# A change to a kernel

A Trainium2 kernel in raw Bass. Each change is traced through the code before it is run; then its result is given, and at the end why.

## The kernel

This version passes the check below. Parts that the changes do not touch are left out, as marked.

~~~python
import concourse.bass as bass
from concourse import mybir
from contextlib import ExitStack
def gated_attention_moe(nc, x, ctx_in, g_xattn, g_ffn, router_w, experts_bias, w1, w3, w2, sw1, sw3, sw2, out):
    fp32 = mybir.dt.float32
    bf16 = mybir.dt.bfloat16
    i32 = mybir.dt.int32
    ALU = mybir.AluOpType
    ACT = mybir.ActivationFunctionType
    X = mybir.AxisListType.X
    P = 128
    B, S, D = x.shape
    NH = 16
    HD = D // NH
    E, _, H = w1.shape
    HC = H // P
    K = 2
    T = 8
    CHUNK = T * P
    CHUNKS = B * S // CHUNK
    TOKEN_WORDS = CHUNK * D
    SCALE = float(HD) ** -0.5
    EPS = 1e-5
    NEG = -1e30
    ROUTED = K * T + E - 1
    HEAD = 3
    TAIL = ROUTED - HEAD
    BLOCKS = ROUTED + T
    FIRST = T + HEAD
    CAND = E * T
    SPARE = E - 1
    REGION = (CAND + SPARE) * P
    XR, YR = 6, 4
    XSLOTS = [len(range(j, ROUTED, XR)) for j in range(XR)]
    SLOTS = [len(range(j, ROUTED, YR)) for j in range(YR)]
    TURN, DOWN = 2, 3
    AHEAD = 2
    FETCH = 5
    LEAD = 12
    GATHERED = 7
    WIDTH = [(NH - g) * HD for g in range(NH)]
    START = [T * sum(WIDTH[:g]) for g in range(NH)]
    PAIRS = T * sum(WIDTH)
    POOL_DIAGS = [g for g in range(NH) if g in (1, 3, 5, 7, 9, 11, 13, 15)]
    DVE_DIAGS = [g for g in range(NH) if g not in POOL_DIAGS]
    PV_COST = 1.2
    QK_AFTER = 2
    def diagonal(g):
        return T * WIDTH[g] / 960 + .06
    FINISH = [("att", "dve", 1, 1.2), ("x1", "dve", 2, 1.3), ("ln2a", "dve", 3, 2.2), ("ln2b0", "act", 6, 0),
              ("ln2b1", "act", 7, 0), ("turn0", "pe", 7, .5), ("turned0", "act", 7, 0), ("turn1", "pe", 8, .5),
              ("turned1", "act", 8, 0), ("logit", "pe", 9, .3), ("top1", "dve", 10, 1.7), ("top2", "dve", 11, 1.7),
              ("rank", "pe", 12, .5), ("pos", "dve", 13, 1.9), ("seq", "pe", 14, .1), ("hit", "dve", 15, .5),
              ("table", "pe", 16, .1), ("tab", "dve", 17, .2)]
    ATTEND = [(("score", g), diagonal(g), 0) for g in DVE_DIAGS + POOL_DIAGS]
    ATTEND += [((name, half), 1.15, 0) for name in ("max", "sub") for half in range(2)]
    ATTEND += [("exp", 0, 0), ("ln1a", 2.2, 0), (("sum", 0), 1.4, 0), (("sum", 1), 1.4, 0)]
    for g in range(NH):
        ATTEND += [(("pv", g), diagonal(g), PV_COST * diagonal(g))]
        if QK_AFTER <= g < QK_AFTER + len(DVE_DIAGS):
            early = DVE_DIAGS[g - QK_AFTER]
            ATTEND += [(("qk", early), diagonal(early), 0)]
    NEXT = ["ln1a"] + [("qk", g) for g in DVE_DIAGS]
    FINISH_DVE = [name for name, engine, _, _ in FINISH if engine == "dve"] + ["share"]
    FINISH_PE = [name for name, engine, _, _ in FINISH if engine == "pe"]
    ATTEND_UNITS = [name for name, _, _ in ATTEND if name != "exp"]
    COMBINE = [(("comb", t), 1.1) for t in range(0, T, 2)]
    def places(blocks, lead, finishes, attends, nexts, combines):
        blocks = [("", 0, 0)] * lead + blocks
        steps = len(blocks) + DOWN if blocks else 1
        at = {}
        spare_dve = [.35 * (lead <= k < len(blocks)) + .27 * (0 <= k - DOWN < len(blocks) and blocks[k - DOWN][0] == "s")
                     for k in range(steps)]
        spare_pe = [.86 * (lead <= k < len(blocks)) + .22 * (lead <= k - TURN < len(blocks)) + .43 * (lead <= k - DOWN < len(blocks)) +
                    .11 * is_routed(blocks, k + AHEAD) for k in range(steps)]
        for name, engine, turn, cost in FINISH if finishes else []:
            turn = min(turn, steps - 1)
            at[name] = turn
            if engine == "dve":
                spare_dve[turn] += cost
            elif engine == "pe":
                spare_pe[turn] += cost
        for n, (name, cost) in enumerate(COMBINE if combines else []):
            at[name] = min(TAIL + GATHERED + 2 * n, steps - 1)
            spare_dve[at[name]] += cost
        if attends:
            for pace in range(100, 10000, 5):
                k, place, dve, pe = 0, {}, 0.0, 0.0
                units = [u for u in ATTEND if nexts or u[0] not in NEXT]
                for name, cd, cp in units:
                    first = place["ln1a"] + 4 if name[0] == "qk" else at["ln2b1"] if name == "ln1a" and finishes else 0
                    while k < min(first, steps - 1) or max(dve + spare_dve[k] + cd / 2, pe + spare_pe[k] + cp / 2) > pace / 100:
                        dve = max(dve + spare_dve[k] - pace / 100, 0.0)
                        pe = max(pe + spare_pe[k] - pace / 100, 0.0)
                        k += 1
                        if k >= steps:
                            break
                    if k >= steps:
                        break
                    place[name] = k
                    dve += cd
                    pe += cp
                if len(place) == len(units):
                    break
            at.update(place)
            if nexts:
                at["ln1b0"] = min(at["ln1a"] + 2, steps - 1)
                at["ln1b1"] = min(at["ln1a"] + 3, steps - 1)
        if finishes:
            at["dexp"] = max(at["exp"], at["top2"]) if attends else at["pos"]
            at["share"] = max(at["dexp"] + 1, at["pos"]) if steps > 1 else 0
        return at
    def blocks_of(m, full=True):
        tail = [("r", 2, r) for r in range(HEAD, ROUTED)] if full else []
        head = ROUTED if m == CHUNKS else HEAD
        return tail + [("s", 1, t) for t in range(T)] + [("r", 1, r) for r in range(head)]
    def is_routed(blocks, k):
        return 0 <= k < len(blocks) and blocks[k][0] == "r"
    def copies(blocks, k):
        return 0 <= k - TURN < len(blocks) or is_routed(blocks, k + AHEAD)
    def copies_of(blocks):
        return sum(copies(blocks, k) for k in range(-AHEAD, len(blocks) + TURN))
    class Step:
        def __init__(self, i, h):
            self.i, self.h = i, h
            self.m = 2 * i + h
            m = self.m
            self.fixed = isinstance(m, int)
            early = self.fixed and m < 2
            self.attends = not self.fixed or m < CHUNKS
            self.blocks = [] if self.fixed and m in (-1, 0, CHUNKS + 1) else blocks_of(m if self.fixed else 2, not early)
            self.steps = len(self.blocks) + DOWN if self.blocks else 1
            self.combines = not early
            self.finishes = not self.fixed or 1 <= m <= CHUNKS
            self.nexts = not self.fixed or m < CHUNKS - 1
            self.lead = LEAD if self.fixed and m == 1 else 0
            self.at = places(self.blocks, self.lead, self.finishes, self.attends, self.nexts,
                             self.combines and not (self.fixed and m > CHUNKS))
            self.norm1 = 0 if self.fixed and m < 0 else 2 * m + 1
            self.buf1 = 0 if self.fixed and m < 0 else 1
            self.norm2 = 2 * m if self.attends else 2 * m - 1
            self.buf2 = 0 if self.attends else 1
            self.n0 = 0 if early else FIRST + (m - 2) * BLOCKS
            self.r0 = 0 if early else HEAD + (m - 2) * ROUTED
            self.s0 = 0 if early else (m - 1) * T
            self.c0 = 0 if early else copies_of(blocks_of(1, False)) + (m - 2) * copies_of(blocks_of(2))
        def units(self, k, names):
            return [u for u in names if self.at.get(u) == k]
        def chunk(self, back):
            return self.m - back
        def parity(self, back):
            return (self.h - back) % 2
        def order(self, back):
            return self.i + (self.h - back - self.parity(back)) // 2
        def copies_through(self, k):
            return self.c0 + sum(copies(self.blocks, j) for j in range(-AHEAD, k + 1))
        def routed_before(self, k):
            return self.r0 + sum(b[0] == "r" for b in self.blocks[:k])
        def shared_before(self, k):
            return self.s0 + sum(b[0] == "s" for b in self.blocks[:k])
    def need(eng, sem, count):
        if not isinstance(count, int) or count > 0:
            eng.wait_ge(sem, count)
    x_f = x.rearrange("b s d -> (b s d)")
    c_f = ctx_in.rearrange("b s d -> (b s d)")
    o_f = out.rearrange("b s d -> (b s d)")
    rows_in = nc.dram_tensor("rows_in", [2 * REGION, D], fp32, kind="Internal").ap()
    rows_out = nc.dram_tensor("rows_out", [2 * REGION, D], fp32, kind="Internal").ap()
    def tokens(flat, at):
        return flat[bass.ds(at, TOKEN_WORDS)].rearrange("(p t d) -> p t d", p=P, t=T)
    stack = ExitStack()
    with stack:
        def sb(name, shape, dt=fp32):
            return stack.enter_context(nc.sbuf_tensor(name, shape, dt))
        def pb(name, shape):
            return stack.enter_context(nc.psum_tensor(name, shape, fp32))
        def sem(name):
            return stack.enter_context(nc.semaphore(name))
        w13 = sb("w13", [P, E + 1, 2 * H])
        w2s = sb("w2s", [P, E + 1, HC * D])
        rw = sb("rw", [E, D])
        rwT = sb("rwT", [P, E])
        bias = sb("bias", [P, E])
        rev = sb("rev", [P, E])
        region = sb("region", [P, 2, E])
        ident = sb("ident", [P, P])
        below = sb("below", [P, P], bf16)
        ones = sb("ones", [P, P], bf16)
        mhalf = sb("mhalf", [P, T])
        eps = sb("eps", [P, T])
        zero = sb("zero", [P, K * T])
        pause = sb("pause", [P, 1])
        pause2 = sb("pause2", [P, 1])
        pause3 = sb("pause3", [P, 1])
        hold = sb("hold", [P, 1])
        num = sb("num", [P, ROUTED])
        owner = sb("owner", [P, E])
        fills = sb("fills", [P, 1])
        cand = sb("cand", [P, 2], bf16)
        candf = sb("candf", [P, 2])
        empty = sb("empty", [P, D])
        gate = sb("gate", [P, 2])
        tg = sb("tg", [P, 2])
        xt = sb("xt", [P, 2, T, D])
        ct = sb("ct", [P, 2, T, D])
        stats = sb("stats", [P, T, 6])
        mv = sb("mv", [P, T, 2])
        ve = sb("ve", [P, T])
        nmean = sb("nmean", [P, T])
        rstd = sb("rstd", [P, 2, T])
        shift = sb("shift", [P, 2, T])
        minus = sb("minus", [P, T])
        xn1 = sb("xn1", [P, T, D])
        prod = sb("prod", [P, PAIRS])
        pv = sb("pv", [P, PAIRS])
        sc = sb("sc", [P, T, NH, NH])
        ex = sb("ex", [P, T, NH, NH])
        mx = sb("mx", [P, T, NH])
        sm = sb("sm", [P, T, NH])
        rs = sb("rs", [P, T, NH])
        att = sb("att", [P, T, D])
        x1 = sb("x1", [P, 2, T, D])
        xn2 = sb("xn2", [P, T, D])
        xnT = sb("xnT", [P, T, P])
        lg = sb("lg", [P, T, E])
        lg2 = sb("lg2", [P, T, E])
# ... lines 227 to 262 left out
        LOGIT = ps_l[:, 0:T * E].rearrange("p (t e) -> p t e", t=T)
        RANK = ps_l[:, T * E:2 * T * E].rearrange("p (t e) -> p t e", t=T)
        COUNT = ps_l[:, 2 * T * E:2 * T * E + E]
        SEQ = ps_l[:, 2 * T * E + E:2 * T * E + E + 1]
        TABLE = ps_l[0:1, 256:256 + 2 * ROUTED]
        names = ("small w cst ident0 ident gates tanh rwt rwtc fill in0 in1 stats mv ve rstd nm shift xn qkp qkd pause pause2 "
                 "score mx sub exp sum rs pv o att x1 xnt xntc logit route d dexp cw mask rank pos posi used "
                 "seqp hit tabp tab sc0 sc1 gu sil eo et y xt turned yev sh part comb out hold pause3").split()
        s = {n: sem("s_" + n) for n in names}
# ... lines 272 to 276 left out
        def diag(buf, g):
            return buf[:, START[g]:START[g] + T * WIDTH[g]]
        def tiled(ap, n):
            return ap.rearrange("p (t w) -> p t w", t=n)
        def paired(ap):
            return ap.rearrange("p (t q d) -> p t q d", t=T, d=HD)
        def by_head(ap):
            return ap.rearrange("p t (q d) -> p t q d", d=HD)
        block = stack.enter_context(nc.Block())
        @block.sync
        def _(sp):
            def load(at, h):
                sp.dma_start(xt[:, h], tokens(x_f, at)).then_inc(s_in[h], 16)
                sp.dma_start(ct[:, h], tokens(c_f, at)).then_inc(s_in[h], 16)
            load(0, 0)
            sp.dma_start(rw[:], router_w).then_inc(s["small"], 16)
# ... lines 293 to 309 left out
            def known(*counts):
                return [c if isinstance(c, int) else sp.to_reg(c) for c in counts]
            def step(st, more):
                blocks = st.blocks
                rows = {}
                def fetch(k):
# ... lines 316 to 319 left out
                    made, scattered, turned = known(chunk + 1 if st.fixed else 1, 16 * K * T * (st.order(back) + 1),
                                                    ROUTED * chunk + (r - XR + 1 if r >= XR else 0) + 1)
                    if r == 0 and st.fixed:
                        sp.wait_ge(s["tab"], made)
                    row = sp.value_load(table[0:1, par, r:r + 1], min_val=0, max_val=CAND + SPARE - 1)
# ... lines 325 to 328 left out
                def store(k):
# ... lines 330 to 336 left out
                    if r == 0:
                        need(sp, s["comb"], combined)
                    if r == ROUTED - 1 and not st.fixed:
                        sp.wait_ge(s["tab"], made_next)
                    sp.dma_start(rows_out[bass.ds(row, P), :], yr[:, j]).then_inc(s_ys[par][j], 16)
                for k in range(FETCH):
                    if k < len(blocks):
                        fetch(k)
                for k in range(st.steps):
                    if k == (0 if st.lead else 3) and more:
                        at = (st.m + 1) * TOKEN_WORDS
                        done, = known(st.m)
                        sp.wait_ge(s["x1"], done)
                        load(at, st.parity(1))
                    if k + FETCH < len(blocks):
                        fetch(k + FETCH)
                    if 0 <= k - DOWN < len(blocks):
                        store(k - DOWN)
            step(Step(0, 1), True)
# ... lines 356 to 362 left out
        def _(pool):
# ... lines 364 to 383 left out
            nc.gpsimd.affine_select(out=ident[:], in_=ident[:], compare_op=ALU.not_equal, fill=1.0, base=0,
                                    pattern=[[-1, P]], channel_multiplier=1).then_inc(s["ident"], 1)
            nc.gpsimd.affine_select(out=below[:], in_=below[:], compare_op=ALU.is_ge, fill=0.0, base=-1,
                                    pattern=[[1, P]], channel_multiplier=-1).then_inc(s["ident"], 1)
            nc.gpsimd.affine_select(out=owner[:], in_=owner[:], compare_op=ALU.is_ge, fill=0.0, base=0,
                                    pattern=[[-T, E]], channel_multiplier=1).then_inc(s["ident"], 1)
            pool.wait_ge(s["ident"], 3)
            nc.gpsimd.affine_select(out=owner[:], in_=owner[:], compare_op=ALU.is_ge, fill=0.0, base=T - 1,
                                    pattern=[[T, E]], channel_multiplier=-1).then_inc(s["ident"], 1)
            pool.wait_ge(s["cst"], 11)
            def inv_std(n, buf):
                pool.wait_ge(s["mv"], T * (n + 1))
                need(pool, s["shift"], n)
                need(pool, s["xn"], T * (n - 1))
                nc.gpsimd.tensor_tensor(ve[:], mv[:, :, 1], eps[:], ALU.add).then_inc(s["ve"], 1)
                nc.gpsimd.tensor_tensor(nmean[:], mv[:, :, 0], minus[:], ALU.mult).then_inc(s["nm"], 1)
                pool.wait_ge(s["ve"], n + 1)
                nc.gpsimd.tensor_tensor(rstd[:, buf], ve[:], mhalf[:], ALU.pow).then_inc(s["rstd"], 1)
                pool.wait_ge(s["nm"], n + 1)
                pool.wait_ge(s["rstd"], n + 1)
                nc.gpsimd.tensor_tensor(shift[:, buf], nmean[:], rstd[:, buf], ALU.mult).then_inc(s["shift"], 1)
            def products(st, diags):
                m = st.m
                if diags[0] == POOL_DIAGS[0]:
                    pool.wait_ge(s["xn"], T * (2 * m if not st.fixed or m > 0 else 1))
                    need(pool, s["score"], NH * m)
                for g in diags:
                    nc.gpsimd.tensor_tensor(tiled(diag(prod, g), T), xn1[:, :, g * HD:],
                                            ct[:, st.h, :, 0:WIDTH[g]], ALU.mult).then_inc(s["qkp"], 1)
            def scatter(st):
                par, c = st.parity(1), st.chunk(1)
                if st.fixed and c == 0:
                    pool.wait_ge(s["fill"], 32)
                pool.wait_ge(s["pos"], c + 1)
                pool.wait_ge(s["comb"], T * (c - 1) + 1) if not isinstance(c, int) or c > 0 else None
                pool.wait_ge(s["xt"], ROUTED * (c - 1) + 1) if not isinstance(c, int) or c > 0 else None
                nc.gpsimd.tensor_tensor(idx[:, par], pos[:], zeroi[:], ALU.add).then_inc(s["posi"], 1)
                pool.wait_ge(s["posi"], c + 1)
                nc.gpsimd.tensor_tensor(pause[:], zero[:, 0:1], zero[:, 1:2], ALU.add).then_inc(s["pause"], 1)
                for k in range(K):
                    for t in range(T):
                        pool.indirect_dma_start(
                            rows_in, bass.IndirectOffsetOnAxis(ap=idx[:, par, k * T + t:k * T + t + 1], axis=0),
                            xn2[:, t], None).then_inc(s_sc[par], 16)
            def gather(st):
                par, c = st.parity(2), st.chunk(2)
                pool.wait_ge(s["out"], 16 * (c + 1))
                for j in range(YR):
                    pool.wait_ge(s_ys[par][j], 16 * SLOTS[j] * (st.order(2) + 1))
                if st.fixed:
                    pool.wait_ge(s["pause2"], c)
                nc.gpsimd.tensor_tensor(pause2[:], zero[:, 0:1], zero[:, 1:2], ALU.add).then_inc(s["pause2"], 1)
                for t in range(T):
                    for k, dst in ((0, ya), (1, yb)):
                        pool.indirect_dma_start(
                            dst[:, t], None, rows_out,
                            bass.IndirectOffsetOnAxis(ap=idx[:, par, k * T + t:k * T + t + 1], axis=0))\
                            .then_inc(s_ga[t], 16)
            def step(st):
                if st.attends:
                    products(st, POOL_DIAGS[:2])
                if st.finishes:
                    inv_std(st.norm2, st.buf2)
                if st.attends:
                    products(st, POOL_DIAGS[2:])
                if st.nexts:
                    inv_std(st.norm1, st.buf1)
                if st.finishes:
                    scatter(st)
                if st.combines:
                    gather(st)
            inv_std(0, 0)
            step(Step(0, 0))
            step(Step(0, 1))
            with pool.Fori(1, CHUNKS // 2 - 1) as i:
                for h in range(2):
                    step(Step(i, h))
            step(Step(CHUNKS // 2 - 1, 0))
            step(Step(CHUNKS // 2 - 1, 1))
            step(Step(CHUNKS // 2, 0))
            step(Step(CHUNKS // 2, 1))
        @block.vector
        def _(dve):
            nc.vector.memset(sc[:], NEG).then_inc(s["route"], 1)
            nc.vector.memset(seq[:], 0.0).then_inc(s["comb"], 1)
            dve.wait_ge(s["cst"], 11)
            dve.wait_ge(s["ident"], 4)
            dve.wait_ge(s["comb"], 1)
            nc.vector.tensor_tensor(cnt[:], owner[:], rev[:], ALU.mult).then_inc(s["route"], 1)
            dve.wait_ge(s["route"], 2)
            nc.vector.reduce_sum(cnt1[:], cnt[:], X).then_inc(s["route"], 1)
            dve.wait_ge(s["route"], 3)
            nc.vector.tensor_scalar(candf[:, 1:2], cnt1[:], -1.0, float(E), ALU.mult, ALU.add).then_inc(s["route"], 1)
            dve.wait_ge(s["route"], 4)
            nc.vector.tensor_copy(cand[:], candf[:]).then_inc(s["route"], 1)
            nc.vector.tensor_scalar(usedf[:], candf[:, 1:2], float(-T * P), None, ALU.mult).then_inc(s["route"], 1)
            dve.wait_ge(s["route"], 6)
            nc.vector.scalar_tensor_tensor(fills[:], candf[:, 0:1], float(P), usedf[:], ALU.mult, ALU.add)\
                .then_inc(s["route"], 1)
            nc.vector.reduce_sum(cnt1[:], owner[:], X).then_inc(s["route"], 1)
            dve.wait_ge(s["route"], 8)
            nc.vector.scalar_tensor_tensor(usedf[:], fills[:], 1.0, cnt1[:], ALU.add, ALU.mult).then_inc(s["route"], 1)
            dve.wait_ge(s["route"], 9)
            nc.vector.tensor_scalar(fills[:], usedf[:], -1.0, None, ALU.add).then_inc(s["route"], 1)
            dve.wait_ge(s["route"], 10)
            R0 = 10
            dve.wait_ge(s["tanh"], 1)
            dve.wait_ge(s["small"], 32)
            def norm_stats(src, n):
                for t in range(T):
                    nc.vector.bn_stats(stats[:, t, :], src[:, t, :]).then_inc(s["stats"], 1)
                dve.wait_ge(s["stats"], T * (n + 1))
                need(dve, s["shift"], n)
                nc.vector.memset(hold[:], 0.0).then_inc(s["hold"], 1)
                for t in range(T):
                    nc.vector.bn_aggr(mv[:, t, :], stats[:, t, :]).then_inc(s["mv"], 1)
            def over_e(ap):
                return ap.unsqueeze(2).broadcast_to([P, T, E])
            LINKS = 20
            def attend(st, unit):
                m, h = st.m, st.h
                ch = ct[:, h]
                nh = st.parity(-1)
                name, g = unit if isinstance(unit, tuple) else (unit, None)
                part = slice(g * T // 2, (g + 1) * T // 2) if name in ("max", "sub", "sum") else None
                if name == "ln1a":
                    dve.wait_ge(s_in[nh], 32 * (st.order(-1) + 1))
                    norm_stats(xt[:, nh], st.norm1)
                elif name == "qk":
                    if g == DVE_DIAGS[0]:
                        dve.wait_ge(s["xn"], T * (st.norm1 + 1))
                    nc.vector.tensor_tensor(tiled(diag(prod, g), T), xn1[:, :, g * HD:], ct[:, nh, :, 0:WIDTH[g]],
                                            ALU.mult).then_inc(s["qkd"], 1)
                elif name == "score":
                    if g in DVE_DIAGS:
                        dve.wait_ge(s["qkd"], len(DVE_DIAGS) * m + DVE_DIAGS.index(g) + 1)
                    else:
                        dve.wait_ge(s["qkp"], len(POOL_DIAGS) * m + POOL_DIAGS.index(g) + 1)
                    nc.vector.tensor_reduce(sc[:, :, g:NH, g], paired(diag(prod, g)), X, ALU.add).then_inc(s["score"], 1)
                elif name == "max":
                    dve.wait_ge(s["score"], NH * (m + 1))
                    nc.vector.reduce_max(mx[:, part], sc[:, part], X).then_inc(s["mx"], 1)
                elif name == "sub":
                    dve.wait_ge(s["mx"], 2 * m + g + 1)
                    nc.vector.tensor_tensor(ex[:, part], sc[:, part], mx[:, part].unsqueeze(3).broadcast_to([P, T // 2, NH, NH]),
                                            ALU.subtract).then_inc(s["sub"], 1)
                elif name == "sum":
                    dve.wait_ge(s["exp"], 2 * m + g + 1)
                    nc.vector.reduce_sum(sm[:, part], ex[:, part], X).then_inc(s["sum"], 1)
                    dve.wait_ge(s["sum"], 2 * m + g + 1)
                    nc.vector.reciprocal(rs[:, part], sm[:, part]).then_inc(s["rs"], 1)
                elif name == "pv":
                    if g == 0:
                        need(dve, s["o"], m)
                        dve.wait_ge(s["exp"], 2 * m + 2)
                    nc.vector.tensor_tensor(paired(diag(pv, g)), by_head(ch)[:, :, 0:NH - g, :],
                                            ex[:, :, g:NH, g].unsqueeze(3).broadcast_to([P, T, NH - g, HD]),
                                            ALU.mult).then_inc(s["pv"], 1)
            def finish(st, unit):
                c, h = st.chunk(1), st.parity(1)
                base = R0 + LINKS * c
                def link(ins, n):
                    ins.then_inc(s["route"], 1)
                    dve.wait_ge(s["route"], base + n)
                def top(k, src):
                    link(nc.vector.reduce_max(m12[:, k], src[:], X), 2 + 6 * k)
                    link(nc.vector.tensor_tensor(eq[:], src[:], over_e(m12[:, k]), ALU.is_equal), 3 + 6 * k)
                    link(nc.vector.tensor_tensor(key[:], eq[:], rev[:].unsqueeze(1).broadcast_to([P, T, E]), ALU.mult), 4 + 6 * k)
                    link(nc.vector.reduce_max(kk[:, k], key[:], X), 5 + 6 * k)
                    link(nc.vector.tensor_tensor(oh[:, k], key[:], over_e(kk[:, k]), ALU.is_equal), 6 + 6 * k)
                if unit == "att":
                    dve.wait_ge(s["rs"], 2 * c + 2)
                    dve.wait_ge(s["o"], c + 1)
                    nc.vector.tensor_tensor(by_head(att[:]), by_head(ps_o[:]),
                                            rs[:].unsqueeze(3).broadcast_to([P, T, NH, HD]), ALU.mult).then_inc(s["att"], 1)
                elif unit == "x1":
                    dve.wait_ge(s["att"], c + 1)
                    nc.vector.scalar_tensor_tensor(x1[:, h], att[:], tg[:, 0:1], xt[:, h], ALU.mult, ALU.add)\
                        .then_inc(s["x1"], 1)
                elif unit == "ln2a":
                    dve.wait_ge(s["x1"], c + 1)
                    nc.vector.memset(hold[:], 0.0).then_inc(s["hold"], 1)
                    norm_stats(x1[:, h], st.norm2)
                elif unit == "top1":
                    dve.wait_ge(s["logit"], c + 1)
                    link(nc.vector.tensor_tensor(lg[:], LOGIT, bias[:].unsqueeze(1).broadcast_to([P, T, E]), ALU.add), 1)
                    top(0, lg)
                elif unit == "top2":
                    link(nc.vector.scalar_tensor_tensor(lg2[:], oh[:, 0], NEG, lg[:], ALU.mult, ALU.add), 7)
                    top(1, lg2)
                    nc.vector.tensor_tensor(mask[:], oh[:, 0], oh[:, 1], ALU.add).then_inc(s["mask"], 1)
                    nc.vector.tensor_tensor(dd[:, 0], m12[:, 1], m12[:, 0], ALU.subtract).then_inc(s["d"], 1)
                elif unit == "pos":
                    dve.wait_ge(s["rank"], c + 1)
                    link(nc.vector.tensor_tensor(posf[:], RANK, region[:, h].unsqueeze(1).broadcast_to([P, T, E]), ALU.add), 13)
                    link(nc.vector.tensor_tensor(posm[:, 0], posf[:], oh[:, 0], ALU.mult), 14)
                    link(nc.vector.tensor_tensor(posm[:, 1], posf[:], oh[:, 1], ALU.mult), 15)
                    need(dve, s["posi"], c)
                    link(nc.vector.reduce_sum(posr[:], posm[:].rearrange("p k t e -> p (k t) e"), X), 16)
                    nc.vector.tensor_copy(pos[:], posr[:]).then_inc(s["pos"], 1)
                    link(nc.vector.tensor_tensor(cnt[:], COUNT, owner[:], ALU.mult), 17)
                    link(nc.vector.reduce_sum(cnt1[:], cnt[:], X), 18)
                    link(nc.vector.tensor_tensor(usedf[:], cnt1[:], fills[:], ALU.is_gt), 19)
                    nc.vector.tensor_copy(used[:], usedf[:]).then_inc(s["used"], 1)
                elif unit == "hit":
                    dve.wait_ge(s["seqp"], c + 1)
                    link(nc.vector.tensor_copy(seq[:], SEQ), 20)
                    nc.vector.tensor_scalar(hit[:], num[:], seq[:], usedf[:], ALU.is_equal, ALU.mult).then_inc(s["hit"], 1)
                elif unit == "tab":
                    dve.wait_ge(s["tabp"], c + 1)
                    nc.vector.tensor_copy(table[0:1, h], TABLE).then_inc(s["tab"], 1)
                elif unit == "share":
                    dve.wait_ge(s["dexp"], c + 1)
                    nc.vector.tensor_scalar(dd[:, 2], dd[:, 1], 1.0, None, ALU.add).then_inc(s["cw"], 1)
                    dve.wait_ge(s["cw"], 4 * c + 1)
                    nc.vector.reciprocal(share[:, 0], dd[:, 2]).then_inc(s["cw"], 1)
                    dve.wait_ge(s["cw"], 4 * c + 2)
                    nc.vector.tensor_tensor(share[:, 1], share[:, 0], dd[:, 1], ALU.mult).then_inc(s["cw"], 1)
                    dve.wait_ge(s["cw"], 4 * c + 3)
                    nc.vector.tensor_scalar(cw[:, h], share[:], tg[:, 1:2], None, ALU.mult).then_inc(s["cw"], 1)
            def expert(st, k):
                blocks = st.blocks
                if 0 <= k < len(blocks):
                    n = st.n0 + k
                    dve.wait_ge(s["sil"], n + 1)
                    need(dve, s["et"], n - 2 if k >= 3 else st.n0)
                    nc.vector.tensor_tensor(eo[:, k % 3], sil[:, k % 2], ps_g[k % 2][:, H:], ALU.mult).then_inc(s["eo"], 1)
                j = k - DOWN
                if 0 <= j < len(blocks) and blocks[j][0] == "s":
                    t = blocks[j][2]
                    par = st.parity(1)
                    dve.wait_ge(s["y"], st.n0 + j + 1)
                    nc.vector.scalar_tensor_tensor(xo[:, par, t], ps_y[j % 2][:, 0:D], tg[:, 1:2], x1[:, par, t],
                                                   ALU.mult, ALU.add).then_inc(s["sh"], 1)
            def combine(st, t0):
                par, c = st.parity(2), st.chunk(2)
                dve.wait_ge(s["cw"], 4 * (c + 1))
                for t in (t0, t0 + 1):
                    dve.wait_ge(s_ga[t], 32 * (c + 1))
                    nc.vector.scalar_tensor_tensor(ya[:, t], ya[:, t], cw[:, par, 0, t:t + 1], xo[:, par, t],
                                                   ALU.mult, ALU.add).then_inc(s["part"], 1)
                for t in (t0, t0 + 1):
                    dve.wait_ge(s["part"], T * c + t + 1)
                    nc.vector.scalar_tensor_tensor(ya[:, t], yb[:, t], cw[:, par, 1, t:t + 1], ya[:, t],
                                                   ALU.mult, ALU.add).then_inc(s["comb"], 1)
            def step(st):
                for k in range(st.lead + st.steps):
                    expert(st, k - st.lead)
                    for unit in st.units(k, FINISH_DVE):
                        finish(st, unit)
                    for unit in st.units(k, ATTEND_UNITS):
                        attend(st, unit)
                    for unit, _ in COMBINE:
                        if st.at.get(unit) == k:
                            combine(st, unit[1])
                if st.combines and not st.attends and st.m == CHUNKS + 1:
                    for t in range(0, T, 2):
                        combine(st, t)
            for unit in NEXT:
                attend(Step(-1, 1), unit)
            step(Step(0, 0))
            step(Step(0, 1))
            with dve.Fori(1, CHUNKS // 2 - 1) as i:
                for h in range(2):
                    step(Step(i, h))
            step(Step(CHUNKS // 2 - 1, 0))
            step(Step(CHUNKS // 2 - 1, 1))
            step(Step(CHUNKS // 2, 0))
            step(Step(CHUNKS // 2, 1))
        @block.scalar
        def _(act):
# ... lines 655 to 661 left out
            def normalise(src, dst, n, buf, half):
                act.wait_ge(s["shift"], n + 1)
                for t in range(half * T // 2, (half + 1) * T // 2):
                    nc.scalar.activation(dst[:, t], src[:, t], ACT.Identity, bias=shift[:, buf, t:t + 1],
                                         scale=rstd[:, buf, t:t + 1]).then_inc(s["xn"], 1)
            def attend(st, unit):
                m = st.m
                if unit in ("ln1b0", "ln1b1"):
                    need(act, s["qkp"], len(POOL_DIAGS) * (m + 1))
                    need(act, s["qkd"], len(DVE_DIAGS) * (m + 1))
                    normalise(xt[:, st.parity(-1)], xn1, st.norm1, st.buf1, unit == "ln1b1")
                elif unit == "exp":
                    for half in range(2):
                        act.wait_ge(s["sub"], 2 * m + half + 1)
                        part = slice(half * T // 2, (half + 1) * T // 2)
                        nc.scalar.activation(ex[:, part], ex[:, part], ACT.Exp, scale=SCALE).then_inc(s["exp"], 1)
            def finish(st, unit):
                c, back = st.chunk(1), 1
                if unit in ("ln2b0", "ln2b1"):
                    if not st.fixed or c > 0:
                        act.wait_ge(s_sc[st.parity(back + 1)], 16 * K * T * (st.order(back + 1) + 1))
                        act.wait_ge(s["xnt"], T * c)
                    normalise(x1[:, st.parity(back)], xn2, st.norm2, st.buf2, unit == "ln2b1")
                elif unit in ("turned0", "turned1"):
                    half = int(unit == "turned1")
                    need(act, s["gu"], st.n0)
                    act.wait_ge(s["xnt"], T * c + T // 2 * (half + 1))
                    nc.scalar.copy(xnT[:, half * T // 2:(half + 1) * T // 2], ps_x[:]).then_inc(s["xntc"], 1)
                elif unit == "dexp":
                    act.wait_ge(s["d"], c + 1)
                    nc.scalar.activation(dd[:, 1], dd[:, 0], ACT.Exp).then_inc(s["dexp"], 1)
            def result(st):
                c = st.chunk(2)
                at = c * TOKEN_WORDS
                at = at if st.fixed else act.snap(at)
                act.wait_ge(s["comb"], T * (c + 1) + 1)
                act.dma_start(tokens(o_f, at), ya[:]).then_inc(s["out"], 16)
            def expert(st, k):
                blocks = st.blocks
                if 0 <= k < len(blocks):
                    n = st.n0 + k
                    act.wait_ge(s["gu"], n + 1)
                    need(act, s["eo"], n - 1 if k >= 2 else st.n0)
                    nc.scalar.activation(sil[:, k % 2], ps_g[k % 2][:, 0:H], ACT.Silu).then_inc(s["sil"], 1)
                if copies(blocks, k):
                    first, last = HC * P, HC * P
                    if 0 <= k - TURN < len(blocks):
                        act.wait_ge(s["et"], st.n0 + k - TURN + 1)
                        first = 0
                    if is_routed(blocks, k + AHEAD):
                        act.wait_ge(s["xt"], st.routed_before(k + AHEAD) + 2)
                        last += P
                    need(act, s["gu"], st.n0 + min(max(k, 0), len(blocks)))
                    need(act, s["y"], st.n0 + max(k - DOWN - 1, 0))
                    nc.scalar.copy(turned[:, k % 3, first:last], ps_e[:, first:last]).then_inc(s["turned"], 1)
                j = k - DOWN
                if 0 <= j < len(blocks) and blocks[j][0] == "r":
                    _, back, r = blocks[j]
                    par = st.parity(back)
# ... lines 721 to 726 left out
            def step(st):
                for k in range(-AHEAD if st.blocks else 0, st.lead + st.steps):
                    expert(st, k - st.lead)
                    for unit in st.units(k, ["ln2b0", "ln2b1", "turned0", "turned1"]):
                        finish(st, unit)
                    for unit in st.units(k, ["exp"]):
                        attend(st, unit)
                    for unit in st.units(k, ["dexp"]):
# ... lines 735 to 752 left out
        def _(pe):
# ... lines 754 to 759 left out
            def attend(st, g):
                m = st.m
                if g == 0:
                    need(pe, s["att"], m)
                pe.wait_ge(s["pv"], NH * m + g + 1)
                half = T // 2
                for n in range(2):
                    last = nc.tensor.matmul(ps_o[:, n * half:(n + 1) * half, g * HD:], ident[:],
                                            tiled(diag(pv, g), T)[:, n * half:(n + 1) * half, :],
                                            start=(g == 0), stop=(g == NH - 1))
                if g == NH - 1:
                    last.then_inc(s["o"], 1)
            def finish(st, unit):
                c = st.chunk(1)
                if unit in ("turn0", "turn1"):
# ... lines 775 to 778 left out
                    for t in range(half * T // 2, (half + 1) * T // 2):
                        nc.tensor.transpose(ps_x[:, t % (T // 2)], xn2[:, t, :], ident[:]).then_inc(s["xnt"], 1)
                elif unit == "logit":
                    pe.wait_ge(s["xntc"], 2 * c + 2)
                    for t in range(T):
                        last = nc.tensor.matmul(LOGIT[:, t], xnT[:, t], rwT[:], start=True, stop=True)
                    last.then_inc(s["logit"], 1)
                elif unit == "rank":
                    pe.wait_ge(s["mask"], c + 1)
                    nc.tensor.matmul(RANK, below[:], mask[:], start=True, stop=False)
# ... lines 789 to 792 left out
                    last.then_inc(s["rank"], 1)
                elif unit == "seq":
                    pe.wait_ge(s["used"], c + 1)
                    nc.tensor.matmul(SEQ, below[:], used[:], start=True, stop=True).then_inc(s["seqp"], 1)
                elif unit == "table":
                    pe.wait_ge(s["hit"], c + 1)
                    for n in range(2):
# ... lines 800 to 802 left out
            def step(st):
                blocks = st.blocks
                which = {}
                def turn_rows(k):
                    _, back, r = blocks[k]
                    q = st.routed_before(k)
                    j = r % XR
                    pe.wait_ge(s_xl[j], 16 * (XSLOTS[j] * st.chunk(back) + r // XR + 1))
                    nc.tensor.transpose(ps_e[:, HC * P:], xr[:, j], ident[:]).then_inc(s["xt"], 1)
                def look_up(k):
                    _, back, r = blocks[k]
                    which[k] = pe.value_load(table[0:1, st.parity(back), ROUTED + r:ROUTED + r + 1], min_val=0, max_val=E)
                def weights(buf, k):
                    return buf[:, E] if blocks[k][0] == "s" else buf[:, bass.ds(which[k], 1)]
                def up(k):
                    n = st.n0 + k
                    if blocks[k][0] == "s":
                        rows = xnT[:, blocks[k][2]]
                        pe.wait_ge(s["xntc"], 2 * st.m)
                    else:
                        rows = turned[:, (k - AHEAD) % 3, HC * P:]
                        pe.wait_ge(s["turned"], st.copies_through(k - AHEAD))
                    need(pe, s["eo"], n - 1 if k >= 2 else st.n0)
                    if k + 1 < len(blocks) and blocks[k + 1][0] == "r" and blocks[k + 1][2] == 0:
                        pe.wait_ge(s["tab"], st.chunk(blocks[k + 1][1]) + 1)
                    nc.tensor.matmul(ps_g[k % 2][:], rows, weights(w13, k), start=True, stop=True).then_inc(s["gu"], 1)
                def turn(k):
                    n = st.n0 + k
                    pe.wait_ge(s["eo"], n + 1)
                    for c in range(HC):
                        last = nc.tensor.transpose(ps_e[:, c * P:(c + 1) * P], eo[:, k % 3, c * P:(c + 1) * P], ident[:])
                    last.then_inc(s["et"], 1)
# ... lines 835 to 851 left out
                for turn_no in range(-AHEAD if blocks else 0, st.lead + st.steps):
                    k = turn_no - st.lead
                    if 0 <= k < len(blocks):
                        up(k)
                    if k >= -1 and is_routed(blocks, k + 1):
                        look_up(k + 1)
                    if 0 <= k - DOWN < len(blocks):
                        down(k - DOWN)
                        which.pop(k - DOWN, None)
                    if copies(blocks, k):
                        need(pe, s["turned"], st.copies_through(k - 1))
                    if 0 <= k - TURN < len(blocks):
                        turn(k - TURN)
                    if is_routed(blocks, k + AHEAD):
                        turn_rows(k + AHEAD)
                    for unit in ATTEND_UNITS:
                        if unit[0] == "pv" and unit in st.at and min(st.at[unit] + 1, st.lead + st.steps - 1) == turn_no:
                            attend(st, unit[1])
                    for unit in st.units(turn_no, FINISH_PE):
# ... lines 871 to 880 left out
_INS = ["x", "ctx_1024", "g_xattn", "g_ffn", "L0_ffn_router_w", "L0_ffn_experts_bias", "L0_ffn_w1", "L0_ffn_w3",
        "L0_ffn_w2", "L0_ffn_sw1", "L0_ffn_sw3", "L0_ffn_sw2"]
def kernel(**inputs):
# ... lines 884 to 889 left out
    for name in _INS:
        a = _np.ascontiguousarray(inputs[name])
        arrays[f"in_{name}"] = a
        args.append(nc.dram_tensor(f"in_{name}", a.shape, _mybir.dt.from_np(a.dtype), kind="ExternalInput").ap())
    shape = inputs["x"].shape
    args.append(nc.dram_tensor("out_0", shape, _mybir.dt.float32, kind="ExternalOutput").ap())
# ... lines 896 to 899 left out
~~~

## The check

Each version is built for the chip and then run in the instruction-level simulator with its race detector on. The run must end, and the outputs must be finite and agree with the reference within bounds. A version can fail by a data race, a semaphore race, a deadlock, NaN or inf, wrong values, a read of memory that it has not written, or a refusal by the build. The simulator fills memory that was never written with NaN and refuses most reads of bytes that still belong to an earlier tile.

## Change 1, to the kernel above

~~~diff
--- before.py
+++ after.py
@@ -43,8 +43,8 @@
     PAIRS = T * sum(WIDTH)
     POOL_DIAGS = [g for g in range(NH) if g in (1, 3, 5, 7, 9, 11, 13, 15)]
     DVE_DIAGS = [g for g in range(NH) if g not in POOL_DIAGS]
-    PV_COST = 1.2
-    QK_AFTER = 2
+    PV_COST = .8
+    QK_AFTER = 1
     def diagonal(g):
         return T * WIDTH[g] / 960 + .06
     FINISH = [("att", "dve", 1, 1.2), ("x1", "dve", 2, 1.3), ("ln2a", "dve", 3, 2.2), ("ln2b0", "act", 6, 0),
@@ -52,15 +52,15 @@
               ("turned1", "act", 8, 0), ("logit", "pe", 9, .3), ("top1", "dve", 10, 1.7), ("top2", "dve", 11, 1.7),
               ("rank", "pe", 12, .5), ("pos", "dve", 13, 1.9), ("seq", "pe", 14, .1), ("hit", "dve", 15, .5),
               ("table", "pe", 16, .1), ("tab", "dve", 17, .2)]
-    ATTEND = [(("score", g), diagonal(g), 0) for g in DVE_DIAGS + POOL_DIAGS]
+    ATTEND = [(("score", g), diagonal(g), 0) for g in POOL_DIAGS]
     ATTEND += [((name, half), 1.15, 0) for name in ("max", "sub") for half in range(2)]
     ATTEND += [("exp", 0, 0), ("ln1a", 2.2, 0), (("sum", 0), 1.4, 0), (("sum", 1), 1.4, 0)]
     for g in range(NH):
         ATTEND += [(("pv", g), diagonal(g), PV_COST * diagonal(g))]
         if QK_AFTER <= g < QK_AFTER + len(DVE_DIAGS):
             early = DVE_DIAGS[g - QK_AFTER]
-            ATTEND += [(("qk", early), diagonal(early), 0)]
-    NEXT = ["ln1a"] + [("qk", g) for g in DVE_DIAGS]
+            ATTEND += [(("qk", early), diagonal(early), 0), (("score", early), diagonal(early), 0)]
+    NEXT = ["ln1a"] + [(name, g) for g in DVE_DIAGS for name in ("qk", "score")]
     FINISH_DVE = [name for name, engine, _, _ in FINISH if engine == "dve"] + ["share"]
     FINISH_PE = [name for name, engine, _, _ in FINISH if engine == "pe"]
     ATTEND_UNITS = [name for name, _, _ in ATTEND if name != "exp"]
@@ -516,7 +516,7 @@
                                             ALU.mult).then_inc(s["qkd"], 1)
                 elif name == "score":
                     if g in DVE_DIAGS:
-                        dve.wait_ge(s["qkd"], len(DVE_DIAGS) * m + DVE_DIAGS.index(g) + 1)
+                        dve.wait_ge(s["qkd"], len(DVE_DIAGS) * (m + 1) + DVE_DIAGS.index(g) + 1)
                     else:
                         dve.wait_ge(s["qkp"], len(POOL_DIAGS) * m + POOL_DIAGS.index(g) + 1)
                     nc.vector.tensor_reduce(sc[:, :, g:NH, g], paired(diag(prod, g)), X, ALU.add).then_inc(s["score"], 1)
~~~

### Trace

1. Hunks.
 - `PV_COST`, `QK_AFTER`: planning constants feeding `places`, which picks turns for DVE and PE units.
 - `ATTEND`: the eight even-diagonal scores leave the head of the list, which now starts with `POOL_DIAGS` scores. Each even score follows its `qk`. Touches `prod`, `sc`, `s["score"]`.
 - `NEXT`: gains ("score", g) for even g, so they run one chunk early, prologue included.
 - `score` wait: `qkd` threshold uses m+1.

2. Do the `qkd` numbers match? The prologue `Step(-1, 1)` has m=-1: wait 8*0+idx+1, just after the qk that brings the count there. Step 0 waits for 9..16, and its qk units raise 9..16. The last attending step has `nexts` False, so neither runs. Closed.

3. Does `s["score"]` still mean what its waiters think? Prologue 8; step 0 adds 8 odd scores, so 16 when `max` waits `NH * (m + 1)` = 16; then 8 early ones make 24. Step m's odd scores take 16m+8 to 16(m+1). Pool's `need(pool, s["score"], NH * m)` is met only after the odd scores of m-1, the readers of the diagonals Pool overwrites. Total for C chunks: 8+8C+8(C-1)=16C. Closed.

4. Can an early score overwrite `sc` under the readers of chunk m? `sum` precedes it on DVE and waits `exp >= 2m+2`; ACT's Exp waited for `sub`, and `sub` waited for `mx`. Both reads of `sc` are finished. `memset(sc)` raised `route`, and DVE waited `route >= 10` before the prologue. For `prod`, the `max` wait covers the early score of the previous chunk before the next `qk`. Closed.

5. Do the moved odd scores still come after Pool can produce them? Pool's `step` runs `products(st, POOL_DIAGS[:2])` (g=1,3), then `inv_std(st.norm2, ...)` when `st.finishes`, then `products(st, POOL_DIAGS[2:])` (g=5...). `inv_std` starts with `pool.wait_ge(s["mv"], T * (n + 1))`. For norm2 those increments come from DVE's `ln2a`, fixed at turn 3. Thus score 5 must lie at turn 3 or later; finish units precede attend units within a turn.

6. Sizes for `places`: tokens are transposed into `xnT` [P,T,P] and contracted against P-row weights, so D=128 is taken, HD=8. `diagonal(g)` = (16-g)/15+.06: 1.06 for g=1, .927 for g=3, .793 for g=5.

7. Run `Step(0, 1)`, m=1: blocks are 8 shared + 3 routed, lead 12, steps 26. `spare_dve` at turns 0 to 3 is 0, 1.2, 1.3, 2.2 (the .35 starts at turn 12).
 DVE units total: odd scores 4.75, max/sub 4.6, ln1a 2.2, sums 2.8, pv 10.03, even qk 5.28, even scores 5.28: 34.94. Finish units add 10.7, and expert work about 6. That is about 51 over 26 turns, so an accepted pace is about 1.95 or more; the clamp at zero only raises it.

8. Place at pace 2.0. Turn 0: score 1 tests .53, dve=1.06. Score 3 tests 1.52, dve=1.987. Score 5 tests 1.987+.397=2.38, too much; advance, dve=0. Turn 1: 1.2+.397=1.60, accepted. Score 5 lands at turn 1. Could another pace push it past turn 2? At 1.75 it takes turn 2 (1.3+.397=1.697); only below about 1.70 does it slip, and those paces cannot hold the total. A larger pace puts it earlier. Before the change, 5.28 of even scores stood ahead of it at the head of the list, which kept the odd ones late.

9. Follow the counts. On entering step 1, qkp=8 and mv=16 (n=0 and n=1). Pool issues g=1 and g=3: qkp=10. Then `inv_std(2, 0)` waits mv >= 24. DVE at turn 1 reaches score 5: `qkp >= 8*1+2+1 = 11`. The 24 needs `ln2a` at turn 3, later in the DVE stream. Pool needs DVE and DVE needs Pool. No other printed code raises either semaphore, and each queue runs in program order.

10. Step 0 escapes: `finishes` is False there, so Pool issues all odd products without `inv_std(norm2)`. Later steps need no study. The elided lines are PE, ACT and SP bodies, and do not hold Pool's order or DVE's placement.

11. The semaphore arithmetic of the moved scores is sound and no overwrite precedes the stall. The circular wait in the second step follows from the static streams on every schedule, given D=128. The forecast is a hang.

Verdict before the run: it deadlocks (chance of passing: 5 in 100).

### Result

The version deadlocked.

~~~text
DeadlockException: Deadlock detected!
simulate(): machine quiescent with 37 timeline(s) still parked — deadlock:
  core 0 I-3198: parked on SemWait { wait: SyncWait { sync_type: semaphore, id: 113, ant_name: Some("s_mv"), wait_mode: sem_ge_imm, wait_value: Some(24), wait_reg: None }, receive_overhead_ns: 8 }
  core 0 I-4237: parked on SemWait { wait: SyncWait { sync_type: semaphore, id: 119, ant_name: Some("s_qkp"), wait_mode: sem_ge_imm, wait_value: Some(11), wait_reg: None }, receive_overhead_ns: 7 }
  core 0 I-6452: parked on SemWait { wait: SyncWait { sync_type: semaphore, id: 117, ant_name: Some("s_shift"), wait_mode: sem_ge_imm, wait_value: Some(3), wait_reg: None }, receive_overhead_ns: 8 }
[cut]
~~~

## Trying a fix

Steps 5, 8 and 9 already found it: I-4237 is DVE's score 5 waiting for s_qkp 11, I-3198 is Pool's inv_std(2, 0) waiting for s_mv 24, which `ln2a` raises; I-6452 waits for s_shift 3 behind it. The timeline list is cut. `places` must keep `POOL_DIAGS[2:]` scores behind `ln2a`; reordering Pool would delay its norm instead.

~~~diff
--- before.py
+++ after.py
@@ -90,4 +90,6 @@
                 for name, cd, cp in units:
                     first = place["ln1a"] + 4 if name[0] == "qk" else at["ln2b1"] if name == "ln1a" and finishes else 0
+                    if finishes and name[0] == "score" and name[1] in POOL_DIAGS[2:]:
+                        first = at["ln2a"]
                     while k < min(first, steps - 1) or max(dve + spare_dve[k] + cd / 2, pe + spare_pe[k] + cp / 2) > pace / 100:
                         dve = max(dve + spare_dve[k] - pace / 100, 0.0)
~~~

Score 5 and the later odd scores now fall at turn 3 or later, where finish units are issued before attend units, so mv reaches 24 first. Step 0 has no finish and is unchanged, and no semaphore count moves. The remaining risk is a later plan: ln1a must still precede what needs the scatter and gather. About ten units of work stand between turn 3 and ln1a, so it should land well before turn 20 in step 1. Chance of passing: 87 in 100.

The patched version passed the check.

The run confirms that `first = at["ln2a"]` cures the stall in the simulator; the patched version was not run on a chip. The change stays whole, but DVE can no longer do score 5 and the later odd scores before turn 3. The cause's "`places` must keep" overstates: issuing both `products` calls before `inv_std(st.norm2, st.buf2)` would break this wait too. No run tried that.

## Why change 1 failed

The deciding rule comes from the code: each stream waits for an increment that stands behind the other's wait. In the passing kernel the same waits stood, but 5.28+1.06+.927 of scores and 2.5 of finish work preceded score 5, more than three turns hold at a pace near 2. Cost estimates gave that protection. A chip would hang too (not run); the Trainium skill's page on hangs lists unsatisfiable semaphore waits as a cause.

The trace in hindsight. The forecast was right; steps 5, 8 and 9 decided it, and they hold. Recounted, the DVE units come to 34.93 (step 7 added rounded terms), which with 10.7 of finish and 6.01 of expert work makes 51.64 over 26 turns, near 1.99. Step 6 inferred D=128 from buffer shapes, because the input shapes are not printed. Step 10 says that the left-out lines are PE, ACT and SP bodies, but lines 364 to 383 stand inside Pool's body and others belong to the set-up and to `kernel`. The forecast does not suffer, because Pool's `step`, `products` and `inv_std` and DVE's `step` are printed. The result settles the main doubt: score 5 was indeed placed ahead of `ln2a`. The patched version adds only a floor to that placement and passes, which bears this out.

To carry over. When units are reordered in a cost-driven placement list, check each wait whose place can shift, also one whose own entry did not move. Any work of the waiting engine that the producer blocks on before its increment, directly or through other engines, must still come earlier in the waiting engine's own stream. A cost total that used to keep the wait late is no guarantee once the list or the costs change.
